# A change to a kernel

A Trainium2 kernel in raw Bass. Each change is traced through the code before it is run; then its result is given, and at the end why.

## The inputs

The reference program's inputs, by name, type and shape:

~~~text
L0_attn_x: float32 [8, 1024, 512]
L0_attn_Wq: float32 [512, 512]
L0_attn_bq: float32 [512]
L0_attn_Wk: float32 [512, 512]
L0_attn_bk: float32 [512]
L0_attn_Wv: float32 [512, 512]
L0_attn_bv: float32 [512]
L0_attn_Wo: float32 [512, 512]
L0_attn_bo: float32 [512]
L0_ffn_fast_b: float32 [16, 16]
L0_ffn_w_fc: float32 [2048, 512]
L0_ffn_w_proj: float32 [512, 2048]
L0_ffn_u: float32 [2048, 16]
L0_ffn_v: float32 [16, 512]
L0_ffn_gate: float32 []
~~~

## The kernel

This version passes the check below. Parts that the changes do not touch are left out, as marked.

~~~python
from contextlib import ExitStack
import concourse.bass as bass
from concourse import mybir
P = 128
BATCH, SEQ, D = 8, 1024, 512
HEADS, HD = 16, 32
HIDDEN, RANK = 2048, 16
WINDOW = 256
STEP = 256
TILES = STEP // P
PER_SEQ = SEQ // STEP
NSTEP = BATCH * PER_SEQ
KD = D // P
KH = HIDDEN // P
GROUP = P // HD
NGROUP = HEADS // GROUP
SLOTS = NGROUP * TILES * GROUP
NKC = WINDOW // P + 1
WIN = NKC * P
RING = 2 * STEP
ST = 3 * HD
HALF = GROUP * TILES // 2
KAPPA = 2.0 ** 15
QK_BITS = 11
LR = 6 * RANK
EXP_LN_SET = 6
EPS = 1e-5
XS = 2.0 ** 11
NEG = -1e38
F32, F16, BF16, U32 = mybir.dt.float32, mybir.dt.float16, mybir.dt.bfloat16, mybir.dt.uint32
ALU, ACT, AX = mybir.AluOpType, mybir.ActivationFunctionType, mybir.AxisListType
RADD, RMAX = bass.bass_isa.ReduceOp.add, bass.bass_isa.ReduceOp.max
A_STATS, A_NORM, XT_SLOT = {36: 0, 46: 1}, {38: 0, 48: 1}, {51: 0, 54: 1}
QK_SLOT = {27: (0, 0), 29: (0, 1), 31: (1, 0), 33: (1, 1), 39: (2, 0), 41: (2, 1), 47: (3, 0), 49: (3, 1)}
V_SLOT = {35: (0, 0), 37: (0, 1), 43: (1, 0), 45: (1, 1)}
QK_POS, V_POS = (2, 3, 5, 7), (4, 6)
STACK_SLOT = {21: 0, 29: 1, 37: 2, 45: 3}
X_SLOT = {24: 0}
XR_SLOT = {16: 0, 17: 1}
WO_SLOT = {18: (0, 0), 19: (0, 1), 21: (1, 0), 23: (1, 1)}
Y_NORM, B_STATS, B_NORM = {23: 0, 27: 1}, {25: 0, 29: 1}, {27: 0, 31: 1}
X2_SLOT = {28: 0, 32: 1}
Z_SLOT = {36: 0}
FF1_SLOT = {40 + 2 * m: m for m in range(8)}
FF2_PIECES = 4
FF2_SLOT = {56 + 2 * n: (n // 4, n % 4) for n in range(8)}
BEGIN, FIRST, DRAIN = -2, 5, 3
LAG_EXP, LAG_PARTS, LAG_SHIFT, LAG_PLACE = 1, 2, 3, 4
LAG_T, LAG_TEXP, LAG_MASK, LAG_PV, LAG_OT_HI, LAG_OT_LO = 12, 13, 14, 16, 17, 18
def need(eng, sem, value):
    if isinstance(value, int) and value <= 0:
        return
    eng.wait_ge(sem, value)
def settled_wait(eng, consts, sem, value):
    if not isinstance(value, int):
        value = eng.to_reg(value)
    eng.wait_ge(consts, 1)
    eng.wait_ge(sem, value)
class Iteration:
    def __init__(self, t, p):
        self.t, self.p = t, p
    def has(self, k):
        return not isinstance(self.t, int) or 0 <= self.t + k < NSTEP
    def step(self, k):
        return self.t + k, (self.p + k) % PER_SEQ
# ... lines 66 to 74 left out
def due(it, table, slot, lag, base):
    for back in range(3):
        entry = table.get(slot - lag + back * SLOTS)
        if entry is not None and it.has(base - back):
            yield (*it.step(base - back), entry)
def lagged(it, slot, lag):
    j = slot - lag
    back = 0 if j >= 0 else 1
    return (it.has(-back), *it.step(-back), j + back * SLOTS)
def block_of(j):
    return j // (TILES * GROUP), j // GROUP % TILES, j % GROUP
# ... lines 86 to 90 left out
def tiles_before(t, p):
    return t * 28 - (0, 12, 8, 4)[p]
def tiles_through(t, p, hg):
    if isinstance(t, int) and t < 0:
        return 0
    return tiles_before(t, p) + tile_of(p, 2 * GROUP * hg + 2 * GROUP - 1)[3] + 1
def batches_before(t, p):
    return t * 7 - (0, 3, 2, 1)[p]
def key_chunks(p, qc):
    c = p * TILES + qc
    return [(i, c - NKC + 1 + i) for i in range(NKC) if c - NKC + 1 + i >= 0]
def prepare(nc, A, W):
    with ExitStack() as ctx:
        def sb(name, shape, dt):
            return ctx.enter_context(nc.sbuf_tensor(name, shape, dt))
        def sem(name):
            return ctx.enter_context(nc.semaphore(name))
        NSTAGE = 6
        stage = [sb(f"stage{i}", [P, 4 * D], F32) for i in range(NSTAGE)]
        NS = 4
        s_hi = [sb(f"s_hi{i}", [P, 4 * D], F16) for i in range(NS)]
        s_lo = [sb(f"s_lo{i}", [P, 4 * D], F16) for i in range(NS)]
        junk = [sb(f"junk{i}", [P, 4 * D], F16) for i in range(2)]
        idb = sb("idb", [P, P], BF16)
        u_in = sb("u_in", [P, KH, RANK], F32)
        u_sc = sb("u_sc", [P, KH, RANK], F32)
        u_r = sb("u_r", [P, KH, RANK], F32)
        u_part = sb("u_part", [P, 3, KH, RANK], BF16)
# ... lines 119 to 144 left out
        ps = [ctx.enter_context(nc.psum_tensor(f"pp{i}", [P, 512], F32)) for i in range(4)]
# ... lines 146 to 148 left out
        s_pool = sem("pool_ready")
# ... lines 150 to 163 left out
        NW = 4
        def piece(n):
            return stage[n % NSTAGE][:, :]
        def wait_loaded(eng, n):
            eng.wait_ge(loaded[n % NSTAGE], 16 * (n // NSTAGE + 1))
        @block.sync
        def _(sp):
            for n, a in enumerate(src):
                if n == 2:
                    sp.dma_start(u_in[:], A["u"].rearrange("(m p) r -> p m r", p=P)).then_inc(s_small, 16)
                    sp.dma_start(v_in[:], A["v"]).then_inc(s_small, 16)
                    with nc.allow_non_contiguous_dma(reason="256 words"):
                        sp.dma_start(fbT[:], A["fast_b"].rearrange("a r -> r a")).then_inc(s_small, 16)
                        sp.dma_start(bqk[:, 0, :], A["bq"].rearrange("(c p) -> p c", p=P)).then_inc(s_small, 16)
                        sp.dma_start(bqk[:, 1, :], A["bk"].rearrange("(c p) -> p c", p=P)).then_inc(s_small, 16)
                    sp.dma_start(gate[:], A["gate"].rearrange("(a b) -> a b", a=1).to_broadcast([P, 1])).then_inc(s_small, 16)
                    sp.dma_start(W["bv"][:], A["bv"].rearrange("(a d) -> a d", a=1).to_broadcast([P, D])).then_inc(s_small, 16)
                    sp.dma_start(W["bo"][:], A["bo"].rearrange("(a d) -> a d", a=1).to_broadcast([P, D])).then_inc(s_small, 16)
                if n >= NSTAGE:
                    sp.wait_ge(s_hi_done, n - NSTAGE + 1)
                d = piece(n).rearrange("p (c i) -> p c i", c=a.shape[1])
                sp.dma_start(d, a).then_inc(loaded[n % NSTAGE], 16)
        @block.gpsimd
        def _(g):
            g.memset(W["idf"][:], 0.0)
            g.memset(W["mask"][:], 0.0)
            g.memset(W["one"][:], 1.0)
            g.memset(W["nhalf"][:], -0.5).then_inc(W["consts"], 1)
            g.memset(W["zsel"][:], -1.0)
            g.memset(W["ksel"][:], 0.0)
            g.memset(W["parts"][:], 0.0)
            g.memset(pow_ex[:], 0.5).then_inc(s_pool, 1)
            g.wait_ge(s_pool, 1)
            g.affine_select(out=W["idf"][:], in_=W["idf"][:], compare_op=ALU.not_equal, fill=1.0, base=0,
                            pattern=[[-1, P]], channel_multiplier=1)
            m0, m2 = W["mask"][:, 0:P], W["mask"][:, WIN - P:WIN]
            g.affine_select(out=m0, in_=m0, compare_op=ALU.is_gt, fill=NEG, base=0,
                            pattern=[[1, P]], channel_multiplier=-1)
            g.affine_select(out=m2, in_=m2, compare_op=ALU.is_ge, fill=NEG, base=0,
                            pattern=[[-1, P]], channel_multiplier=1)
            for col, group in ((0, 3), (1, 5)):
                zs = W["zsel"][:, col:col + 1]
                last = g.affine_select(out=zs, in_=zs, compare_op=ALU.is_ge, fill=0.0, base=-group * RANK,
                                       pattern=[[0, 1]], channel_multiplier=1)
            last.then_inc(s_pool, 1)
            g.wait_ge(s_pool, 2)
            g.tensor_copy(W["idh"][:], W["idf"][:])
            g.tensor_copy(idb[:], W["idf"][:]).then_inc(s_pool, 1)
            for part in range(2):
                last = g.affine_select(out=W["ksel"][:], in_=W["ksel"][:], compare_op=ALU.not_equal, fill=KAPPA,
                                       base=-ST - part * GROUP, pattern=[[-1, GROUP]], channel_multiplier=1)
                last.then_inc(s_ksel, 1)
                g.wait_ge(s_ksel, part + 1)
            for h in range(HEADS):
                r = h % GROUP
                last = g.tensor_copy(W["QK3"][ST:P, h, 1:, :].rearrange("p b n -> p (b n)"),
                                     W["ksel"][ST:P, r:r + 1].to_broadcast([P - ST, RING]))
            last.then_inc(s_ksel, 1)
            g.wait_ge(s_ksel, 3)
            for n, (c0, c1) in enumerate(((0, 2), (2, 4), (4, 9))):
                g.wait_ge(s_red, n + 1)
                g.partition_all_reduce(redA[:, c0:c1], red[:, c0:c1], P, RMAX).then_inc(s_red_all, 1)
            g.wait_ge(s_red, 4)
            g.partition_all_reduce(vss[:, 1:2], vss[:, 0:1], P, RADD).then_inc(s_red_all, 1)
            g.wait_ge(s_bounds, 1)
            g.tensor_tensor(pow_out[:], pow_in[:], pow_ex[:], ALU.pow).then_inc(s_red_all, 1)
# ... lines 230 to 232 left out
        T_JOB = jobs.index(("t1", 0, 0))
        S2_JOB = jobs.index("s2")
        def owner(n):
            return "act" if jobs[n][0] in ("t1", "t2") or (jobs[n][0] == "w" and n % 2) else "dve"
        def rank(n):
            return sum(owner(k) == owner(n) for k in range(n + 1))
# ... lines 239 to 266 left out
        def _(pe):
            pe.wait_ge(s_pool, 3)
            for n, job in enumerate(jobs):
                if n >= 4:
                    pe.wait_ge(s_ev[owner(n - 4)], rank(n - 4))
                b = ps[n % 4]
                bh = b[:, :].bitcast(F16)
                if job == "vp":
                    pe.wait_ge(dch, 1)
                    for k in range(KD):
                        last = pe.matmul(b[:, k * LR:(k + 1) * LR], v_in[:, k * P:(k + 1) * P], fb6[:],
                                         start=True, stop=True)
                elif job == "s2":
                    pe.wait_ge(s_red, 5)
                    for c in range(KD):
                        last = pe.transpose(b[:, c * P:(c + 1) * P], s2c[:, c:c + 1].to_broadcast([P, P]),
                                            W["idf"][:])
                elif job[0] == "t1":
                    _, n4, h = job
                    pe.wait_ge(s_hi_done, NW + n4 + 1)
                    for k in range(KD):
                        for mm in range(2):
                            m = 2 * h + mm
                            last = pe.transpose(bh[:, k * 256 + mm * P:k * 256 + mm * P + P],
                                                s_hi[n4 % NS][:, m * D + k * P:m * D + k * P + P], W["idh"][:])
                elif job[0] == "t2":
                    _, c, h = job
                    pe.wait_ge(s_hi_done, NW + 4 + c + 1)
                    for m in range(8):
                        last = pe.transpose(bh[:, m * P:m * P + P],
                                            s_hi[c % NS][:, (8 * h + m) * P:(8 * h + m + 1) * P], W["idh"][:])
                elif job[0] == "u":
                    h = job[1]
                    pe.wait_ge(s_red, 6)
                    bb = b[:, :].bitcast(BF16)
                    for m in range(8):
                        last = pe.transpose(bb[0:LR, m * P:m * P + P], u_stack[:, 8 * h + m, :], idb[:])
                else:
                    _, w, c = job
                    pe.wait_ge(s_hi_done, w + 1)
                    for part, t in enumerate((s_hi, s_lo)):
                        for k in range(KD):
                            last = pe.transpose(bh[:, (part * KD + k) * P:(part * KD + k + 1) * P],
                                                t[w % NS][:, c * D + k * P:c * D + k * P + P], W["idh"][:])
                last.then_inc(s_pt, 1)
        @block.scalar
        def _(act):
            act.add_instruction(mybir.InstLoadActFuncSet(act_func_set_id=EXP_LN_SET, engine=act.engine,
                                                         name=nc.get_next_instruction_name(), ins=[], outs=[]))
            for w in range(NW):
                act.wait_ge(s_scales, w // 2 + 1)
                act.activation(s_hi[w][:], piece(w), ACT.Identity, scale=sW[:, w:w + 1]).then_inc(s_act_hi, 1)
            for m in range(8):
                n = NW + m
                s, w = (s1, 4) if m < 4 else (s2, 1)
                c0 = w * (m % 4)
                if m < 2:
                    evacuate(act, "act", 4 * m, 4 * m + 4)
                if m == 2:
                    evacuate(act, "act", 8, 16)
                wait_loaded(act, n)
                if m >= 2:
                    act.wait_ge(s_sums, m - 1)
                for c in range(w):
                    cols = slice(c * 4 * D // w, (c + 1) * 4 * D // w)
                    ins = act.activation(junk[m % 2][:, cols], piece(n)[:, cols], ACT.Abs,
                                         accum_out=s[:, c0 + c:c0 + c + 1])
                ins.then_inc(s_sums, 1)
                if m >= 2:
                    evacuate(act, "act", T_JOB + 2 * (m - 2), T_JOB + 2 * (m - 1))
            evacuate(act, "act", T_JOB + 12, T_JOB + 16)
# ... lines 338 to 340 left out
            def then(ins, sem=dch):
                count[sem.name] = count.get(sem.name, 0) + 1
                ins.then_inc(sem, 1)
                v.wait_ge(sem, count[sem.name])
# ... lines 345 to 454 left out
def steps(nc, A, W, out):
    with ExitStack() as ctx:
        def sb(name, shape, dt):
            return ctx.enter_context(nc.sbuf_tensor(name, shape, dt))
        def bank(name):
            return ctx.enter_context(nc.psum_tensor(name, [P, 512], F32))
        def sem(name):
            return ctx.enter_context(nc.semaphore(name))
        xa = sb("xa", [P, TILES, D], F32)
        xT = sb("xT", [P, 2, KD, STEP], F16)
        qk32 = sb("qk32", [P, 2, 2, STEP], F32)
        qkp = sb("qkp", [P, NGROUP, 2, 2, STEP], F16)
        QK3 = W["QK3"]
        Q3, K3 = QK3[:, :, 0, :], QK3[:, :, 1:, :].rearrange("p h b n -> p h (b n)")
        V = sb("V", [P, SEQ // P, D], F32)
        NSM, NPT = 4, 8
        Sm = sb("Sm", [P, NSM, WIN], F32)
        nmax = sb("nmax", [P, 2, TILES * GROUP], F32)
        sums = sb("sums", [P, 2, TILES * GROUP], F32)
# ... lines 474 to 478 left out
        PT = sb("PT", [P, NPT, 3, P], F32)
        OT = sb("OT", [P, 2, NGROUP, STEP], F16)
        yb = sb("yb", [P, TILES, D], F32)
        x1 = sb("x1", [P, 2, TILES, D], F32)
        x2T = sb("x2T", [P, 2, KD, STEP], F16)
# ... lines 484 to 495 left out
        Ab, Cb = bank("Ab"), bank("Cb")
        SHIFT = slice(2 * WIN, 2 * WIN + STEP)
        def shift_rows(j):
            return Sb[j % 2][:, :].bitcast(F16)[ST:P, SHIFT]
        names = """xa_in0 xa_in1 a_st a_mv a_ve a_rs a_xn a_xh
            A_full A_free  qk_hi_done qk_lo_done stacked0 stacked1 stacked2 stacked3
            S_full S_done S_exp lse_done isum_done shift_cd shift_a shift_b parts_hi parts_done shift_full shift_done
            T_full T_exp T_masked PV_done OT_hi OT_lo
            xr_in0 xr_in1 y_st y_mv y_ve y_rs y_n x1_done b_st b_mv b_ve b_rs b_xn b_xh
            C_full C_free z_hi z_r1 z_mid z_done F_full0 F_full1 F_free0 F_free1 r2_hi r2_sq r2_lo
            c_st c_mv c_ve c_rs c_n c_out stored0 stored1""".split()
        M = {n: sem(n) for n in names}
        NA = 8
        NC = 5
        NF = 5
        def xrow(ap, t, i):
            if isinstance(t, int):
                r0 = t * STEP + i * P
                return ap[r0:r0 + P, :]
            return ap[bass.ds(t * STEP + i * P, P), :]
        block = ctx.enter_context(nc.Block())
        @block.sync
        def _(sp):
            def load_x(t, i):
                need(sp, M["A_full"], (t - 1) * NA + i + 1)
                sp.dma_start(xa[:, i, :], xrow(A["x"], t, i)).then_inc(M[f"xa_in{i}"], 16)
            def stack(t, p, hg):
                ring = 1 + p % (RING // STEP)
                used = tiles_through(t - 1, (p - 1) % PER_SEQ, hg)
                if not isinstance(used, int):
                    used = sp.to_reg(used)
                sp.wait_ge(M["qk_hi_done"], t * NGROUP + hg + 1)
                sp.wait_ge(M["qk_lo_done"], t * NGROUP + hg + 1)
                need(sp, M["T_full"], used)
                for r in range(GROUP):
                    pieces = qkp[r * HD:(r + 1) * HD, hg].rearrange("p w a n -> p (w a) n")
                    for term, (qpart, kpart) in enumerate(((0, 0), (0, 1), (1, 0))):
                        kplace = 2 + kpart
                        sp.dma_start(QK3[term * HD:(term + 1) * HD, hg * GROUP + r, 0:ring + 1:ring],
                                     pieces[:, qpart:kplace + 1:kplace - qpart]).then_inc(M[f"stacked{hg}"], 16)
            def body(it):
                for s in range(SLOTS):
                    for t, p, _ in due(it, X_SLOT, s, 0, 3):
                        for i in range(TILES):
                            load_x(t, i)
                    for t, p, hg in due(it, STACK_SLOT, s, 0, 1):
                        stack(t, p, hg)
                    for t, p, (i, piece) in due(it, FF2_SLOT, s, 6, -1):
                        if piece == FF2_PIECES - 1:
                            sp.wait_ge(M["c_out"], t * TILES + i + 1)
                            sp.dma_start(xrow(out, t, i), yc[:, i, :]).then_inc(M[f"stored{i}"], 16)
                    for t, p, i in due(it, XR_SLOT, s, 0, -1):
                        need(sp, M["c_out"], (t - 2) * TILES + i + 1)
                        sp.dma_start(x1[:, p % 2, i, :], xrow(A["x"], t, i)).then_inc(M[f"xr_in{i}"], 16)
            for i in range(TILES):
                load_x(0, i)
            run_iterations(sp, body)
            for i in range(TILES):
                sp.wait_ge(M[f"stored{i}"], 16 * NSTEP)
        @block.tensor
        def _(pe):
# ... lines 557 to 598 left out
            def weighted_values(t, p, hg, half):
                n = tile_of(p, 8 * hg + half * GROUP + GROUP - 1)[3]
                pe.wait_ge(M["T_masked"], tiles_before(t, p) + n + 1)
                first = half == 0 or p == 0
                if first:
                    need(pe, M["OT_lo"], t * NGROUP + hg)
                pe.wait_ge(M["A_free"], t * NA + V_POS[1] + 1)
                c0 = (p - 1 + half) * TILES
                spans = ((c0 + 1, 1, 0, STEP), (c0, 0, 0, P)) if half == 0 else ((c0, 0, 0, STEP), (c0 + 1, 2, P, P))
                for k, (c, blk, q0, width) in enumerate(spans):
                    for r in range(GROUP):
                        h = hg * GROUP + r
                        src = PT[:, (n - GROUP + 1 + r) % NPT].rearrange("p b n -> p (b n)")
                        mm = pe.matmul(Ob[r * HD:(r + 1) * HD, q0:q0 + width], V[:, c, h * HD:(h + 1) * HD],
                                       src[:, blk * P:blk * P + width], start=(first and k == 0),
                                       stop=(half == 1 and k == 1), skip_group_check=True)
                mm.then_inc(M["PV_done"], 1)
            def product3(outp, a, b):
                n = 0
                for pa, pb in ((0, 0), (0, 1), (1, 0)):
                    for k in range(KD):
                        mm = pe.matmul(outp, a(pa, k), b(pb, k), start=(n == 0), stop=(n == 3 * KD - 1),
                                       skip_group_check=True)
                        n += 1
                return mm
            def a_transposes(t, i):
                need(pe, M["A_free"], t * NA + i)
                pe.wait_ge(M["a_xn"], t * TILES + i + 1)
                for k in range(KD):
                    mm = pe.transpose(Ab[:, k * P:(k + 1) * P], xa[:, i, k * P:(k + 1) * P], W["idf"][:])
                mm.then_inc(M["A_full"], 1)
            def values(t, i, half):
                if half == 0:
                    need(pe, M["A_free"], t * NA + V_POS[i])
                cols = slice(half * D // 2, (half + 1) * D // 2)
                mm = product3(Ab[:, cols], lambda a, k: xT[:, a, k, i * P:(i + 1) * P],
                              lambda a, k: W["w"][:, 2, a, k, cols])
                if half == 1:
                    mm.then_inc(M["A_full"], 1)
            def queries_keys(t, hg, w):
                if w == 0:
                    need(pe, M["A_free"], t * NA + QK_POS[hg])
                mm = product3(Ab[:, w * STEP:(w + 1) * STEP],
                              lambda a, k: W["w"][:, w, a, k, hg * P:(hg + 1) * P],
                              lambda a, k: xT[:, a, k, :])
                if w == 1:
                    mm.then_inc(M["A_full"], 1)
            def out_projection(t, i, half):
                if half == 0:
                    need(pe, M["z_r1"], t)
                    need(pe, M["C_free"], t * (NC - 1) + i)
                pe.wait_ge(M["OT_hi"], (t + 1) * NGROUP)
                pe.wait_ge(M["OT_lo"], (t + 1) * NGROUP)
                cols = slice(half * D // 2, (half + 1) * D // 2)
                mm = product3(Cb[:, cols], lambda a, k: OT[:, a, k, i * P:(i + 1) * P],
                              lambda a, k: W["w"][:, 3, a, k, cols])
                if half == 1:
                    mm.then_inc(M["C_full"], 1)
            def c_transposes(t, i):
                need(pe, M["C_free"], t * (NC - 1) + 2 + i)
                pe.wait_ge(M["b_xn"], t * TILES + i + 1)
                for k in range(KD):
                    mm = pe.transpose(Cb[:, k * P:(k + 1) * P], yb[:, i, k * P:(k + 1) * P], W["idf"][:])
                mm.then_inc(M["C_full"], 1)
            def low_rank(t):
                pe.wait_ge(M["C_free"], t * (NC - 1) + 2 * TILES)
                mm = product3(Cb[0:LR, 0:STEP], lambda a, k: W["v"][:, a, k, :], lambda a, k: x2T[:, a, k, :])
                mm.then_inc(M["C_full"], 1)
            def hidden(t, m):
                b = m % 2
                need(pe, M[f"F_free{b}"], t * NF + m // 2)
                for half in range(2):
                    mc = 2 * m + half
                    for k in range(KD):
                        for part in range(2):
                            pe.matmul(Fb[b][:, half * STEP:(half + 1) * STEP],
                                      W["t1"][:, k, mc * P:(mc + 1) * P], x2T[:, part, k, :],
                                      start=(half == 0 and k == 0 and part == 0), stop=False,
                                      skip_group_check=True)
            def hidden_low_rank(t, m):
                if m == 0:
                    pe.wait_ge(M["z_done"], t + 1)
                b = m % 2
                for half in range(2):
                    mc = 2 * m + half
                    mm = pe.matmul(Fb[b][:, half * STEP:(half + 1) * STEP], W["u"][:, mc * P:(mc + 1) * P],
                                   z6[:], start=False, stop=True, skip_group_check=True)
                mm.then_inc(M[f"F_full{b}"], 1)
# ... lines 687 to 701 left out
            def body(it):
                for s in range(SLOTS):
# ... lines 704 to 710 left out
                        weighted_values(t, p, i // 8, i // GROUP % 2)
                    for t, p, m in due(it, FF1_SLOT, s, 1, -1):
                        hidden_low_rank(t, m)
                    for t, p, i in due(it, XT_SLOT, s, 0, 3):
                        a_transposes(t, i)
                    for t, p, (i, half) in due(it, V_SLOT, s, 0, 2):
                        values(t, i, half)
                    for t, p, (hg, w) in due(it, QK_SLOT, s, 0, 2):
                        queries_keys(t, hg, w)
                    for t, p, (i, half) in due(it, WO_SLOT, s, 0, -1):
                        out_projection(t, i, half)
                    for t, p, i in due(it, X2_SLOT, s, 0, -1):
                        c_transposes(t, i)
                    for t, p, _ in due(it, Z_SLOT, s, 0, -1):
                        low_rank(t)
                    for t, p, m in due(it, FF1_SLOT, s, 0, -1):
# ... lines 727 to 734 left out
        def _(act):
# ... lines 736 to 756 left out
            def out_hi(t, p, hg):
                act.wait_ge(M["PV_done"], batches_before(t, p) + (2 * hg + 2 if p else hg + 1))
                need(act, M["C_full"], (t - 1) * NC + 2)
                act.activation(OT[:, 0, hg, :], Ob[:, 0:STEP], ACT.Copy).then_inc(M["OT_hi"], 1)
            def a_hi(t, i):
                act.wait_ge(M["A_full"], t * NA + i + 1)
                act.activation(xT[:, 0, :, i * P:(i + 1) * P], Ab[:, :].rearrange("p (k n) -> p k n", k=KD),
                               ACT.Copy).then_inc(M["a_xh"], 1)
            def qk_bias(t, hg):
                act.wait_ge(M["A_full"], t * NA + QK_POS[hg] + 1)
                need(act, M["qk_hi_done"], t * NGROUP + hg - 1)
                need(act, M["qk_lo_done"], t * NGROUP + hg - 1)
                act.activation(qk32[:, hg % 2, 0], Ab[:, 0:STEP], ACT.Identity, bias=W["bqs"][:, 0, hg:hg + 1],
                               scale=W["c"][:, 0:1])
                act.activation(qk32[:, hg % 2, 1], Ab[:, STEP:2 * STEP], ACT.Identity,
                               bias=W["bqs"][:, 1, hg:hg + 1], scale=W["c"][:, 1:2]).then_inc(M["A_free"], 1)
            def b_hi(t, i):
                act.wait_ge(M["C_full"], t * NC + 2 + i + 1)
                need(act, M["F_full1"], t * NF - 1)
                act.activation(x2T[:, 0, :, i * P:(i + 1) * P], Cb[:, :].rearrange("p (k n) -> p k n", k=KD),
                               ACT.Copy).then_inc(M["b_xh"], 1)
            def z_first(t):
                act.wait_ge(M["C_full"], t * NC + 5)
                act.activation(z_h[:], Cb[0:LR, 0:STEP], ACT.Copy).then_inc(M["z_hi"], 1)
            def z_second(t):
                act.wait_ge(M["z_r1"], t + 1)
                act.activation(z_m[:], z_r[:], ACT.Copy).then_inc(M["z_mid"], 1)
            def relu(t, m):
                b = m % 2
                act.wait_ge(M[f"F_full{b}"], t * NF + m // 2 + 1)
                need(act, M["r2_sq"], t * (KH // 2) + m - 1)
                for half in range(2):
                    ins = act.activation(r32[:, b, half * STEP:(half + 1) * STEP],
                                         Fb[b][:, half * STEP:(half + 1) * STEP], ACT.Relu,
                                         scale=W["c1"][:, 2 * m + half:2 * m + half + 1])
                ins.then_inc(M[f"F_free{b}"], 1)
            def square_hi(t, m):
                act.wait_ge(M[f"F_free{m % 2}"], t * NF + m // 2 + 1)
                need(act, M["F_full1"], t * NF)
                act.activation(r2[:, 0, 2 * m:2 * m + 2, :].rearrange("p m n -> p (m n)"), r32[:, m % 2],
                               ACT.Square).then_inc(M["r2_hi"], 1)
            def body(it):
                for s in range(SLOTS):
# ... lines 800 to 808 left out
                        relu(t, m)
                    for t, p, m in due(it, FF1_SLOT, s, 3, -1):
                        square_hi(t, m)
                    for t, p, i in due(it, XT_SLOT, s, 1, 3):
                        a_hi(t, i)
                    for t, p, i in due(it, X2_SLOT, s, 1, -1):
                        b_hi(t, i)
                    for t, p, (hg, w) in due(it, QK_SLOT, s, 1, 2):
                        if w == 1:
# ... lines 818 to 827 left out
        def _(v):
            def masked_scores(t, p, j):
                hg, qc, r = block_of(j)
                c0 = key_chunks(p, qc)[0][0] * P
                need(v, M["S_exp"], t * SLOTS + j - NSM + 1)
                if j % 8 == 0:
                    need(v, M["shift_a"], t * NGROUP + hg - 1)
                settled_wait(v, W["consts"], M["S_full"], t * SLOTS + j + 1)
                v.tensor_tensor_reduce(Sm[:, j % NSM, c0:WIN], Sb[j % 2][:, c0:WIN], W["mask"][:, c0:WIN],
                                       W["c"][:, 3:4], 3e38, ALU.add, ALU.min,
                                       nmax[:, hg % 2, j % 8:j % 8 + 1]).then_inc(M["S_done"], 1)
# ... lines 839 to 843 left out
            def out_lo(t, hg):
                v.wait_ge(M["OT_hi"], t * NGROUP + hg + 1)
                v.tensor_tensor(OT[:, 1, hg, :], Ob[:, 0:STEP], OT[:, 0, hg, :], ALU.subtract).then_inc(M["OT_lo"], 1)
            def ln_stats(k, row, x, n):
                v.bn_stats(lnst[:, row, :], x).then_inc(M[k + "_st"], 1)
                settled_wait(v, W["consts"], M[k + "_st"], n + 1)
                v.bn_aggr(lnmv[:, row, :], lnst[:, row, :]).then_inc(M[k + "_mv"], 1)
                v.wait_ge(M[k + "_mv"], n + 1)
# ... lines 852 to 857 left out
            def a_norm(t, i):
                n = t * TILES + i
                v.wait_ge(M["a_rs"], n + 1)
                v.tensor_scalar(xa[:, i, :], xa[:, i, :], lnmv[:, 0, 0:1], lnrs[:, 0, 0:1], ALU.subtract,
                                ALU.mult).then_inc(M["a_xn"], 1)
            def a_lo(t, i):
                v.wait_ge(M["a_xh"], t * TILES + i + 1)
                v.tensor_tensor(xT[:, 1, :, i * P:(i + 1) * P], Ab[:, :].rearrange("p (k n) -> p k n", k=KD),
                                xT[:, 0, :, i * P:(i + 1) * P], ALU.subtract).then_inc(M["A_free"], 1)
            def v_evacuate(t, p, i):
                v.wait_ge(M["A_full"], t * NA + V_POS[i] + 1)
                need(v, M["PV_done"], batches_before(t, p) - 16)
                v.scalar_tensor_tensor(V[:, p * TILES + i, :], Ab[:, :], W["c"][:, 2:3], W["bv"][:],
                                       ALU.mult, ALU.add).then_inc(M["A_free"], 1)
            def qk_hi(t, hg):
                v.wait_ge(M["A_free"], t * NA + QK_POS[hg] + 1)
                need(v, M[f"stacked{hg}"], t * 3 * GROUP * 16)
                v.tensor_copy(qkp[:, hg, :, 0], qk32[:, hg % 2]).then_inc(M["qk_hi_done"], 1)
            def y_evacuate(t, i):
                v.wait_ge(M["C_full"], t * NC + i + 1)
                need(v, M["C_full"], (t - 1) * NC + TILES + i + 1)
                v.scalar_tensor_tensor(yb[:, i], Cb[:, :], W["c"][:, 4:5], W["bo"][:], ALU.mult,
                                       ALU.add).then_inc(M["C_free"], 1)
            def y_stats(t, i):
                n = t * TILES + i
                v.wait_ge(M["C_free"], t * (NC - 1) + i + 1)
                ln_stats("y", 1, yb[:, i], n)
                v.tensor_scalar(lnve[:, 1, :], lnmv[:, 1, 1:2], EPS, None, ALU.add).then_inc(M["y_ve"], 1)
            def y_norm(t, i):
                n = t * TILES + i
                v.wait_ge(M["y_rs"], n + 1)
                v.tensor_scalar(yb[:, i], yb[:, i], lnmv[:, 1, 0:1], lnrs[:, 1, 0:1], ALU.subtract,
                                ALU.mult).then_inc(M["y_n"], 1)
# ... lines 891 to 896 left out
            def b_norm(t, p, i):
                n = t * TILES + i
                v.wait_ge(M["b_rs"], n + 1)
                v.tensor_scalar(yb[:, i], x1[:, p % 2, i, :], lnmv[:, 2, 0:1], lnrs[:, 2, 0:1], ALU.subtract,
                                ALU.mult).then_inc(M["b_xn"], 1)
            def b_lo(t, i):
                v.wait_ge(M["b_xh"], t * TILES + i + 1)
                v.tensor_tensor(x2T[:, 1, :, i * P:(i + 1) * P], Cb[:, :].rearrange("p (k n) -> p k n", k=KD),
                                x2T[:, 0, :, i * P:(i + 1) * P], ALU.subtract).then_inc(M["C_free"], 1)
            def z_rest(t):
                v.wait_ge(M["z_hi"], t + 1)
                need(v, M["z_done"], t)
                v.scalar_tensor_tensor(z_r[:], z_h[:], W["zsel"][0:LR, 0:1], Cb[0:LR, 0:STEP], ALU.mult,
                                       ALU.add).then_inc(M["z_r1"], 1)
# ... lines 911 to 920 left out
            def c_evacuate(t, i):
                v.wait_ge(M[f"F_full{i}"], (t + 1) * NF)
                need(v, M[f"stored{i}"], t * 16)
                v.tensor_tensor(yc[:, i, :], Fb[i][:, :], W["s2"][:], ALU.mult).then_inc(M[f"F_free{i}"], 1)
# ... lines 925 to 934 left out
            def body(it):
                for s in range(SLOTS):
# ... lines 937 to 939 left out
                    for t, p, (i, half) in due(it, V_SLOT, s, 1, 2):
                        if half == 1:
                            v_evacuate(t, p, i)
                    for t, p, i in due(it, XT_SLOT, s, 2, 3):
                        a_lo(t, i)
                    for t, p, i in due(it, X2_SLOT, s, 2, -1):
                        b_lo(t, i)
                    for t, p, (i, half) in due(it, WO_SLOT, s, 1, -1):
                        if half == 1:
# ... lines 949 to 988 left out
            def rstd(k, row, n):
                g.wait_ge(M[k + "_ve"], n + 1)
                g.tensor_tensor(lnrs[:, row, 0:1], lnve[:, row, :], W["nhalf"][:], ALU.pow).then_inc(M[k + "_rs"], 1)
# ... lines 992 to 1012 left out
                settled_wait(g, W["consts"], M["T_exp"], tiles_before(t, p) + n + 1)
# ... lines 1014 to 1020 left out
            def qk_lo(t, hg):
                g.wait_ge(M["qk_hi_done"], t * NGROUP + hg + 1)
                g.tensor_tensor(qkp[:, hg, :, 1], qk32[:, hg % 2], qkp[:, hg, :, 0],
                                ALU.subtract).then_inc(M["qk_lo_done"], 1)
# ... lines 1025 to 1028 left out
                g.tensor_tensor(x1[:, p % 2, i, :], yb[:, i], x1[:, p % 2, i, :], ALU.add).then_inc(M["x1_done"], 1)
# ... lines 1030 to 1033 left out
            def second_residual(t, p, i):
                n = t * TILES + i
                g.wait_ge(M["c_n"], n + 1)
                g.tensor_tensor(yc[:, i, :], yc[:, i, :], x1[:, p % 2, i, :], ALU.add).then_inc(M["c_out"], 1)
# ... lines 1038 to 1066 left out
def build(nc, A, out):
    with ExitStack() as ctx:
        def sb(name, shape, dt):
            return ctx.enter_context(nc.sbuf_tensor(name, shape, dt))
        W = {
# ... lines 1072 to 1076 left out
            "bo": sb("bo_rows", [P, D], F32), "bv": sb("bv_rows", [P, D], F32),
            "s2": sb("s2_rows", [P, D], F32),
            "mask": sb("mask", [P, WIN], F32),
            "idf": sb("idf", [P, P], F32), "idh": sb("idh", [P, P], F16),
            "nhalf": sb("nhalf", [P, 1], F32), "one": sb("one", [P, 1], F32), "zsel": sb("zsel", [P, 2], F32),
            "c": sb("scales", [P, 14], F32), "c1": sb("c1", [P, KH], F32),
            "bqs": sb("bqs", [P, 2, KD], F32),
# ... lines 1084 to 1086 left out
            "consts": ctx.enter_context(nc.semaphore("consts_ready")),
# ... lines 1088 to 1090 left out
def kernel(**inputs):
# ... lines 1092 to 1096 left out
    for name, a in inputs.items():
# ... lines 1098 to 1104 left out
        A[short] = nc.dram_tensor(f"in_{short}", a.shape, mybir.dt.from_np(a.dtype), kind="ExternalInput").ap()
    out = nc.dram_tensor("out_0", (BATCH * SEQ, D), F32, kind="ExternalOutput").ap()
# ... lines 1107 to 1110 left out
~~~

## The check

Each version is built for the chip and then run in the instruction-level simulator with its race detector on. The run must end, and the outputs must be finite and agree with the reference within bounds. A version can fail by a data race, a semaphore race, a deadlock, NaN or inf, wrong values, a read of memory that it has not written, or a refusal by the build. The simulator fills memory that was never written with NaN and refuses most reads of bytes that still belong to an earlier tile. The race detector takes semaphore waits and drains, with what follows from them, as order. Queue order serves between TensorE's matmuls and transposes, except in the row-tile case below; on another engine it does not order a compute instruction's write after an earlier compute instruction's read, whatever the distance. It also counts as data races, when nothing orders them, two engines on one PSUM bank and 32-partition quadrant, reads included; two matmuls from different row tiles of one tiling mode into one bank and quadrant; and two Pool instructions in which different Q7 cores both read or both write the same 16 partitions, the cores being counted from each operand's start partition. A wait on an engine's compute instruction covers its earlier compute instructions. Most reads of SBUF or PSUM bytes last written under another tensor's name are refused, padding included.

## Change 1, to the kernel above

~~~diff
--- before.py
+++ after.py
@@ -30,20 +30,20 @@
 F32, F16, BF16, U32 = mybir.dt.float32, mybir.dt.float16, mybir.dt.bfloat16, mybir.dt.uint32
 ALU, ACT, AX = mybir.AluOpType, mybir.ActivationFunctionType, mybir.AxisListType
 RADD, RMAX = bass.bass_isa.ReduceOp.add, bass.bass_isa.ReduceOp.max
-A_STATS, A_NORM, XT_SLOT = {36: 0, 46: 1}, {38: 0, 48: 1}, {51: 0, 54: 1}
+A_STATS, A_NORM, A_SPLIT = {36: 0, 46: 1}, {38: 0, 48: 1}, {48: 0, 52: 1}
 QK_SLOT = {27: (0, 0), 29: (0, 1), 31: (1, 0), 33: (1, 1), 39: (2, 0), 41: (2, 1), 47: (3, 0), 49: (3, 1)}
 V_SLOT = {35: (0, 0), 37: (0, 1), 43: (1, 0), 45: (1, 1)}
-QK_POS, V_POS = (2, 3, 5, 7), (4, 6)
-STACK_SLOT = {21: 0, 29: 1, 37: 2, 45: 3}
+QK_POS, V_POS = (0, 1, 3, 5), (2, 4)
+STACK_SLOT = {22: 0, 31: 1, 38: 2, 45: 3}
 X_SLOT = {24: 0}
 XR_SLOT = {16: 0, 17: 1}
 WO_SLOT = {18: (0, 0), 19: (0, 1), 21: (1, 0), 23: (1, 1)}
 Y_NORM, B_STATS, B_NORM = {23: 0, 27: 1}, {25: 0, 29: 1}, {27: 0, 31: 1}
-X2_SLOT = {28: 0, 32: 1}
-Z_SLOT = {36: 0}
-FF1_SLOT = {40 + 2 * m: m for m in range(8)}
+B_SPLIT = {28: 0, 32: 1}
+Z_SLOT = {37: 0}
+FF1_SLOT = {42 + 2 * m: m for m in range(8)}
 FF2_PIECES = 4
-FF2_SLOT = {56 + 2 * n: (n // 4, n % 4) for n in range(8)}
+FF2_SLOT = {58 + 2 * n: (n // 4, n % 4) for n in range(8)}
 BEGIN, FIRST, DRAIN = -2, 5, 3
 LAG_EXP, LAG_PARTS, LAG_SHIFT, LAG_PLACE = 1, 2, 3, 4
 LAG_T, LAG_TEXP, LAG_MASK, LAG_PV, LAG_OT_HI, LAG_OT_LO = 12, 13, 14, 16, 17, 18
@@ -112,6 +112,7 @@
         s_lo = [sb(f"s_lo{i}", [P, 4 * D], F16) for i in range(NS)]
         junk = [sb(f"junk{i}", [P, 4 * D], F16) for i in range(2)]
         idb = sb("idb", [P, P], BF16)
+        idf = sb("idf", [P, P], F32)
         u_in = sb("u_in", [P, KH, RANK], F32)
         u_sc = sb("u_sc", [P, KH, RANK], F32)
         u_r = sb("u_r", [P, KH, RANK], F32)
@@ -185,7 +186,7 @@
                 sp.dma_start(d, a).then_inc(loaded[n % NSTAGE], 16)
         @block.gpsimd
         def _(g):
-            g.memset(W["idf"][:], 0.0)
+            g.memset(idf[:], 0.0)
             g.memset(W["mask"][:], 0.0)
             g.memset(W["one"][:], 1.0)
             g.memset(W["nhalf"][:], -0.5).then_inc(W["consts"], 1)
@@ -194,7 +195,7 @@
             g.memset(W["parts"][:], 0.0)
             g.memset(pow_ex[:], 0.5).then_inc(s_pool, 1)
             g.wait_ge(s_pool, 1)
-            g.affine_select(out=W["idf"][:], in_=W["idf"][:], compare_op=ALU.not_equal, fill=1.0, base=0,
+            g.affine_select(out=idf[:], in_=idf[:], compare_op=ALU.not_equal, fill=1.0, base=0,
                             pattern=[[-1, P]], channel_multiplier=1)
             m0, m2 = W["mask"][:, 0:P], W["mask"][:, WIN - P:WIN]
             g.affine_select(out=m0, in_=m0, compare_op=ALU.is_gt, fill=NEG, base=0,
@@ -207,8 +208,8 @@
                                        pattern=[[0, 1]], channel_multiplier=1)
             last.then_inc(s_pool, 1)
             g.wait_ge(s_pool, 2)
-            g.tensor_copy(W["idh"][:], W["idf"][:])
-            g.tensor_copy(idb[:], W["idf"][:]).then_inc(s_pool, 1)
+            g.tensor_copy(W["idh"][:], idf[:])
+            g.tensor_copy(idb[:], idf[:]).then_inc(s_pool, 1)
             for part in range(2):
                 last = g.affine_select(out=W["ksel"][:], in_=W["ksel"][:], compare_op=ALU.not_equal, fill=KAPPA,
                                        base=-ST - part * GROUP, pattern=[[-1, GROUP]], channel_multiplier=1)
@@ -280,7 +281,7 @@
                     pe.wait_ge(s_red, 5)
                     for c in range(KD):
                         last = pe.transpose(b[:, c * P:(c + 1) * P], s2c[:, c:c + 1].to_broadcast([P, P]),
-                                            W["idf"][:])
+                                            idf[:])
                 elif job[0] == "t1":
                     _, n4, h = job
                     pe.wait_ge(s_hi_done, NW + n4 + 1)
@@ -461,13 +462,14 @@
         def sem(name):
             return ctx.enter_context(nc.semaphore(name))
         xa = sb("xa", [P, TILES, D], F32)
+        xs = sb("xs", [P, 2, D], F16)
         xT = sb("xT", [P, 2, KD, STEP], F16)
         qk32 = sb("qk32", [P, 2, 2, STEP], F32)
         qkp = sb("qkp", [P, NGROUP, 2, 2, STEP], F16)
         QK3 = W["QK3"]
         Q3, K3 = QK3[:, :, 0, :], QK3[:, :, 1:, :].rearrange("p h b n -> p h (b n)")
         V = sb("V", [P, SEQ // P, D], F32)
-        NSM, NPT = 4, 8
+        NSM, NPT = 3, 8
         Sm = sb("Sm", [P, NSM, WIN], F32)
         nmax = sb("nmax", [P, 2, TILES * GROUP], F32)
         sums = sb("sums", [P, 2, TILES * GROUP], F32)
@@ -497,16 +499,16 @@
         SHIFT = slice(2 * WIN, 2 * WIN + STEP)
         def shift_rows(j):
             return Sb[j % 2][:, :].bitcast(F16)[ST:P, SHIFT]
-        names = """xa_in0 xa_in1 a_st a_mv a_ve a_rs a_xn a_xh
+        names = """xa_in0 xa_in1 a_st a_mv a_ve a_rs a_xn a_xh a_xl xT_in0 xT_in1 x2T_in0 x2T_in1
             A_full A_free  qk_hi_done qk_lo_done stacked0 stacked1 stacked2 stacked3
             S_full S_done S_exp lse_done isum_done shift_cd shift_a shift_b parts_hi parts_done shift_full shift_done
             T_full T_exp T_masked PV_done OT_hi OT_lo
-            xr_in0 xr_in1 y_st y_mv y_ve y_rs y_n x1_done b_st b_mv b_ve b_rs b_xn b_xh
+            xr_in0 xr_in1 y_st y_mv y_ve y_rs y_n x1_done b_st b_mv b_ve b_rs b_xn b_xh b_xl
             C_full C_free z_hi z_r1 z_mid z_done F_full0 F_full1 F_free0 F_free1 r2_hi r2_sq r2_lo
             c_st c_mv c_ve c_rs c_n c_out stored0 stored1""".split()
         M = {n: sem(n) for n in names}
-        NA = 8
-        NC = 5
+        NA = 6
+        NC = 3
         NF = 5
         def xrow(ap, t, i):
             if isinstance(t, int):
@@ -517,8 +519,26 @@
         @block.sync
         def _(sp):
             def load_x(t, i):
-                need(sp, M["A_full"], (t - 1) * NA + i + 1)
+                need(sp, M["a_xl"], (t - 1) * TILES + i + 1)
                 sp.dma_start(xa[:, i, :], xrow(A["x"], t, i)).then_inc(M[f"xa_in{i}"], 16)
+            def turn_x(t, i):
+                split, used = t * TILES + i + 1, t * NA
+                if not isinstance(t, int):
+                    split, used = sp.to_reg(split), sp.to_reg(used)
+                sp.wait_ge(W["consts"], 1)
+                sp.wait_ge(M["a_xl"], split)
+                need(sp, M["A_full"], used)
+                sp.dma_start(xT[:, :, :, i * P:(i + 1) * P].rearrange("p a k n -> p (a k) n"),
+                             xs[:].rearrange("p a d -> p (a d)"), transpose=True).then_inc(M[f"xT_in{i}"], 16)
+            def turn_x2(t, i):
+                split, used = t * TILES + i + 1, t * NF - 1
+                if not isinstance(t, int):
+                    split, used = sp.to_reg(split), sp.to_reg(used)
+                sp.wait_ge(W["consts"], 1)
+                sp.wait_ge(M["b_xl"], split)
+                need(sp, M["F_full1"], used)
+                sp.dma_start(x2T[:, :, :, i * P:(i + 1) * P].rearrange("p a k n -> p (a k) n"),
+                             xs[:].rearrange("p a d -> p (a d)"), transpose=True).then_inc(M[f"x2T_in{i}"], 16)
             def stack(t, p, hg):
                 ring = 1 + p % (RING // STEP)
                 used = tiles_through(t - 1, (p - 1) % PER_SEQ, hg)
@@ -538,6 +558,10 @@
                     for t, p, _ in due(it, X_SLOT, s, 0, 3):
                         for i in range(TILES):
                             load_x(t, i)
+                    for t, p, i in due(it, A_SPLIT, s, 2, 3):
+                        turn_x(t, i)
+                    for t, p, i in due(it, B_SPLIT, s, 2, -1):
+                        turn_x2(t, i)
                     for t, p, hg in due(it, STACK_SLOT, s, 0, 1):
                         stack(t, p, hg)
                     for t, p, (i, piece) in due(it, FF2_SLOT, s, 6, -1):
@@ -621,15 +645,10 @@
                                        skip_group_check=True)
                         n += 1
                 return mm
-            def a_transposes(t, i):
-                need(pe, M["A_free"], t * NA + i)
-                pe.wait_ge(M["a_xn"], t * TILES + i + 1)
-                for k in range(KD):
-                    mm = pe.transpose(Ab[:, k * P:(k + 1) * P], xa[:, i, k * P:(k + 1) * P], W["idf"][:])
-                mm.then_inc(M["A_full"], 1)
             def values(t, i, half):
                 if half == 0:
                     need(pe, M["A_free"], t * NA + V_POS[i])
+                    pe.wait_ge(M[f"xT_in{i}"], (t + 1) * 16)
                 cols = slice(half * D // 2, (half + 1) * D // 2)
                 mm = product3(Ab[:, cols], lambda a, k: xT[:, a, k, i * P:(i + 1) * P],
                               lambda a, k: W["w"][:, 2, a, k, cols])
@@ -638,6 +657,8 @@
             def queries_keys(t, hg, w):
                 if w == 0:
                     need(pe, M["A_free"], t * NA + QK_POS[hg])
+                    pe.wait_ge(M["xT_in0"], (t + 1) * 16)
+                    pe.wait_ge(M["xT_in1"], (t + 1) * 16)
                 mm = product3(Ab[:, w * STEP:(w + 1) * STEP],
                               lambda a, k: W["w"][:, w, a, k, hg * P:(hg + 1) * P],
                               lambda a, k: xT[:, a, k, :])
@@ -646,7 +667,7 @@
             def out_projection(t, i, half):
                 if half == 0:
                     need(pe, M["z_r1"], t)
-                    need(pe, M["C_free"], t * (NC - 1) + i)
+                    need(pe, M["C_free"], t * TILES + i)
                 pe.wait_ge(M["OT_hi"], (t + 1) * NGROUP)
                 pe.wait_ge(M["OT_lo"], (t + 1) * NGROUP)
                 cols = slice(half * D // 2, (half + 1) * D // 2)
@@ -654,14 +675,10 @@
                               lambda a, k: W["w"][:, 3, a, k, cols])
                 if half == 1:
                     mm.then_inc(M["C_full"], 1)
-            def c_transposes(t, i):
-                need(pe, M["C_free"], t * (NC - 1) + 2 + i)
-                pe.wait_ge(M["b_xn"], t * TILES + i + 1)
-                for k in range(KD):
-                    mm = pe.transpose(Cb[:, k * P:(k + 1) * P], yb[:, i, k * P:(k + 1) * P], W["idf"][:])
-                mm.then_inc(M["C_full"], 1)
             def low_rank(t):
-                pe.wait_ge(M["C_free"], t * (NC - 1) + 2 * TILES)
+                pe.wait_ge(M["C_free"], (t + 1) * TILES)
+                pe.wait_ge(M["x2T_in0"], (t + 1) * 16)
+                pe.wait_ge(M["x2T_in1"], (t + 1) * 16)
                 mm = product3(Cb[0:LR, 0:STEP], lambda a, k: W["v"][:, a, k, :], lambda a, k: x2T[:, a, k, :])
                 mm.then_inc(M["C_full"], 1)
             def hidden(t, m):
@@ -711,16 +728,12 @@
                         weighted_values(t, p, i // 8, i // GROUP % 2)
                     for t, p, m in due(it, FF1_SLOT, s, 1, -1):
                         hidden_low_rank(t, m)
-                    for t, p, i in due(it, XT_SLOT, s, 0, 3):
-                        a_transposes(t, i)
                     for t, p, (i, half) in due(it, V_SLOT, s, 0, 2):
                         values(t, i, half)
                     for t, p, (hg, w) in due(it, QK_SLOT, s, 0, 2):
                         queries_keys(t, hg, w)
                     for t, p, (i, half) in due(it, WO_SLOT, s, 0, -1):
                         out_projection(t, i, half)
-                    for t, p, i in due(it, X2_SLOT, s, 0, -1):
-                        c_transposes(t, i)
                     for t, p, _ in due(it, Z_SLOT, s, 0, -1):
                         low_rank(t)
                     for t, p, m in due(it, FF1_SLOT, s, 0, -1):
@@ -759,9 +772,12 @@
                 need(act, M["C_full"], (t - 1) * NC + 2)
                 act.activation(OT[:, 0, hg, :], Ob[:, 0:STEP], ACT.Copy).then_inc(M["OT_hi"], 1)
             def a_hi(t, i):
-                act.wait_ge(M["A_full"], t * NA + i + 1)
-                act.activation(xT[:, 0, :, i * P:(i + 1) * P], Ab[:, :].rearrange("p (k n) -> p k n", k=KD),
-                               ACT.Copy).then_inc(M["a_xh"], 1)
+                act.wait_ge(M["a_xn"], t * TILES + i + 1)
+                if i == 0:
+                    need(act, M["x2T_in1"], (t - 3) * 16)
+                else:
+                    act.wait_ge(M["xT_in0"], (t + 1) * 16)
+                act.activation(xs[:, 0, :], xa[:, i, :], ACT.Copy).then_inc(M["a_xh"], 1)
             def qk_bias(t, hg):
                 act.wait_ge(M["A_full"], t * NA + QK_POS[hg] + 1)
                 need(act, M["qk_hi_done"], t * NGROUP + hg - 1)
@@ -771,12 +787,14 @@
                 act.activation(qk32[:, hg % 2, 1], Ab[:, STEP:2 * STEP], ACT.Identity,
                                bias=W["bqs"][:, 1, hg:hg + 1], scale=W["c"][:, 1:2]).then_inc(M["A_free"], 1)
             def b_hi(t, i):
-                act.wait_ge(M["C_full"], t * NC + 2 + i + 1)
-                need(act, M["F_full1"], t * NF - 1)
-                act.activation(x2T[:, 0, :, i * P:(i + 1) * P], Cb[:, :].rearrange("p (k n) -> p k n", k=KD),
-                               ACT.Copy).then_inc(M["b_xh"], 1)
+                act.wait_ge(M["b_xn"], t * TILES + i + 1)
+                if i == 0:
+                    act.wait_ge(M["xT_in1"], (min(t + 4, NSTEP) if isinstance(t, int) else t + 4) * 16)
+                else:
+                    act.wait_ge(M["x2T_in0"], (t + 1) * 16)
+                act.activation(xs[:, 0, :], yb[:, i], ACT.Copy).then_inc(M["b_xh"], 1)
             def z_first(t):
-                act.wait_ge(M["C_full"], t * NC + 5)
+                act.wait_ge(M["C_full"], (t + 1) * NC)
                 act.activation(z_h[:], Cb[0:LR, 0:STEP], ACT.Copy).then_inc(M["z_hi"], 1)
             def z_second(t):
                 act.wait_ge(M["z_r1"], t + 1)
@@ -809,9 +827,9 @@
                         relu(t, m)
                     for t, p, m in due(it, FF1_SLOT, s, 3, -1):
                         square_hi(t, m)
-                    for t, p, i in due(it, XT_SLOT, s, 1, 3):
+                    for t, p, i in due(it, A_SPLIT, s, 0, 3):
                         a_hi(t, i)
-                    for t, p, i in due(it, X2_SLOT, s, 1, -1):
+                    for t, p, i in due(it, B_SPLIT, s, 0, -1):
                         b_hi(t, i)
                     for t, p, (hg, w) in due(it, QK_SLOT, s, 1, 2):
                         if w == 1:
@@ -862,8 +880,7 @@
                                 ALU.mult).then_inc(M["a_xn"], 1)
             def a_lo(t, i):
                 v.wait_ge(M["a_xh"], t * TILES + i + 1)
-                v.tensor_tensor(xT[:, 1, :, i * P:(i + 1) * P], Ab[:, :].rearrange("p (k n) -> p k n", k=KD),
-                                xT[:, 0, :, i * P:(i + 1) * P], ALU.subtract).then_inc(M["A_free"], 1)
+                v.tensor_tensor(xs[:, 1, :], xa[:, i, :], xs[:, 0, :], ALU.subtract).then_inc(M["a_xl"], 1)
             def v_evacuate(t, p, i):
                 v.wait_ge(M["A_full"], t * NA + V_POS[i] + 1)
                 need(v, M["PV_done"], batches_before(t, p) - 16)
@@ -875,12 +892,11 @@
                 v.tensor_copy(qkp[:, hg, :, 0], qk32[:, hg % 2]).then_inc(M["qk_hi_done"], 1)
             def y_evacuate(t, i):
                 v.wait_ge(M["C_full"], t * NC + i + 1)
-                need(v, M["C_full"], (t - 1) * NC + TILES + i + 1)
                 v.scalar_tensor_tensor(yb[:, i], Cb[:, :], W["c"][:, 4:5], W["bo"][:], ALU.mult,
                                        ALU.add).then_inc(M["C_free"], 1)
             def y_stats(t, i):
                 n = t * TILES + i
-                v.wait_ge(M["C_free"], t * (NC - 1) + i + 1)
+                v.wait_ge(M["C_free"], t * TILES + i + 1)
                 ln_stats("y", 1, yb[:, i], n)
                 v.tensor_scalar(lnve[:, 1, :], lnmv[:, 1, 1:2], EPS, None, ALU.add).then_inc(M["y_ve"], 1)
             def y_norm(t, i):
@@ -901,8 +917,7 @@
                                 ALU.mult).then_inc(M["b_xn"], 1)
             def b_lo(t, i):
                 v.wait_ge(M["b_xh"], t * TILES + i + 1)
-                v.tensor_tensor(x2T[:, 1, :, i * P:(i + 1) * P], Cb[:, :].rearrange("p (k n) -> p k n", k=KD),
-                                x2T[:, 0, :, i * P:(i + 1) * P], ALU.subtract).then_inc(M["C_free"], 1)
+                v.tensor_tensor(xs[:, 1, :], yb[:, i], xs[:, 0, :], ALU.subtract).then_inc(M["b_xl"], 1)
             def z_rest(t):
                 v.wait_ge(M["z_hi"], t + 1)
                 need(v, M["z_done"], t)
@@ -940,9 +955,9 @@
                     for t, p, (i, half) in due(it, V_SLOT, s, 1, 2):
                         if half == 1:
                             v_evacuate(t, p, i)
-                    for t, p, i in due(it, XT_SLOT, s, 2, 3):
+                    for t, p, i in due(it, A_SPLIT, s, 1, 3):
                         a_lo(t, i)
-                    for t, p, i in due(it, X2_SLOT, s, 2, -1):
+                    for t, p, i in due(it, B_SPLIT, s, 1, -1):
                         b_lo(t, i)
                     for t, p, (i, half) in due(it, WO_SLOT, s, 1, -1):
                         if half == 1:
@@ -1077,7 +1092,7 @@
             "bo": sb("bo_rows", [P, D], F32), "bv": sb("bv_rows", [P, D], F32),
             "s2": sb("s2_rows", [P, D], F32),
             "mask": sb("mask", [P, WIN], F32),
-            "idf": sb("idf", [P, P], F32), "idh": sb("idh", [P, P], F16),
+            "idh": sb("idh", [P, P], F16),
             "nhalf": sb("nhalf", [P, 1], F32), "one": sb("one", [P, 1], F32), "zsel": sb("zsel", [P, 2], F32),
             "c": sb("scales", [P, 14], F32), "c1": sb("c1", [P, KH], F32),
             "bqs": sb("bqs", [P, 2, KD], F32),
~~~

### Trace

1. Hunks in the order of the diff.
   - Slot tables: XT_SLOT becomes A_SPLIT {48, 52} and X2_SLOT becomes B_SPLIT {28, 32}. QK_POS is (0,1,3,5) and V_POS is (2,4). STACK, Z, FF1 and FF2 slots move.
   - prepare: `idf` moves from W to a local tensor of 512 bytes per partition; its memset, select, copies and transpose operand follow.
   - steps: `xs` [P,2,D] F16 is new, and NSM goes 4 to 3 with `Sm[:, NSM, WIN]`.
   - Semaphores: a_xl, b_xl, xT_in0/1 and x2T_in0/1 are new. NA goes 8 to 6 and NC 5 to 3.
   - SP: load_x waits a_xl; turn_x and turn_x2 are new DMA transposes out of xs; the body calls them at lag 2.
   - PE: a_transposes and c_transposes go; values, queries_keys and low_rank wait on the DMAs; C_free counts in units of TILES.
   - ACT: a_hi and b_hi write xs[:,0] from xa and yb; z_first counts in NC.
   - DVE: a_lo and b_lo write xs[:,1]; y_evacuate drops one C_full wait.
   - W loses idf.

2. Space in steps: xs adds 2*512*2 = 2048 bytes. Sm loses 384*4 = 1536 and idf loses 512. The net change is 0. In prepare idf moves from W to the local scope, also net 0.

3. Does prepare initialise the local idf before use? The memset is followed by `g.wait_ge(s_pool, 1)`, then the select, `s_pool` 2 and the copies. PE starts with `pe.wait_ge(s_pool, 3)`. Both removed transposes were the printed step users of `W["idf"]`. This closes.

4. Transpose legality: the DMA is issued from SP, which is HWDGE; it is 2-byte, its destination is SBUF, and it has 128 partitions and 8 blocks of 128 columns. Destination starts are multiples of 256 bytes within xT, and `(a k)` merges because a steps KD*STEP. The Trainium skill's DMA page says two transposing streams corrupt each other; both transposes here come from SP, one stream.

5. Order of xs users. SLOTS = 4*2*4 = 32. In iteration T: slot 0 is b(T-2,1), slot 16 is a(T+2,0), slot 20 is a(T+2,1), slot 28 is b(T-1,0).
   - a(t,0) follows b(t-4,1), whose DMA brings x2T_in1 to (t-3)*16: `need(act, M["x2T_in1"], (t - 3) * 16)` matches.
   - b(t,0) follows a(t+3,1), count (t+4)*16, capped by min at NSTEP: it matches.
   - i=1 waits the i=0 DMA.
   - a_lo waits a_xh, so the write of xs[:,1] inherits ACT's DMA wait. A DMA follows a_xl, so a_hi's overwrite follows a_lo's read. Closed.

6. xT reuse: turn_x(t,i) waits `A_full` >= t*6. Step t-1 has four QK groups and two V groups, so all its readers are finished. Positions in slot order: QK0 at 29 is 0, QK1 at 33 is 1, V0 at 37 is 2, QK2 at 41 is 3, V1 at 45 is 4, QK3 at 49 is 5. The constants agree. A_free rises six times per step (four qk_bias, two v_evacuate).

7. x2T reuse: F_full1 rises 4 times by hidden_low_rank, and NF = 5 counts the fifth from ff_out (left out). t*5-1 means m=7 of step t-1 is complete. hidden_low_rank(t-1,7) is at slot 57, i.e. slot 25 of T=t+1; turn_x2(t,0) comes at slot 30. There is no cycle.

8. Cb and yb: C_full is 3 per step and C_free 2. out_projection(t,0) keeps `z_r1` >= t, so the low-rank product has been read. Does y_evacuate(t+1,i) overwrite yb while b_hi or b_lo(t,i) reads it? C_full from out_projection(t+1) follows low_rank(t) on PE (slot 5 before slot 18 of T=t+2). low_rank waited x2T_in0 and x2T_in1, whose DMAs waited b_xl. Both reads are covered, without using DVE queue order.

9. xa: load_x(t,i) waits a_xl of step t-1, tile i. That increment follows a_lo's read and, through a_xh, ACT's read. Closed.

10. Stack waits: for hg0 at slot 22, the T tiles of the previous step end at 7+12 = 19. hg1: 27 before 31. hg2: 35 before 38. hg3: 43 before 45. SP is not stuck there. FF2's last store is at slot 78 = slot 14 with back 2, inside `range(3)`. XR at slots 16 and 17 needs c_out, with that store at 14. Closed.

11. NSM = 3: does the Sm ring still match its wait? `Sm[:, j % NSM, c0:WIN]` uses j local to the step, while the wait is `need(v, M["S_exp"], t * SLOTS + j - NSM + 1)`, a count over all steps. Within a step, j=3 writes slot 0 and waits 32t+1, which is exp of j=0: correct. Across steps, 32 % 3 = 2, so the ring restarts out of phase:
    - step t, j=29, 30, 31 use slots 2, 0, 1;
    - step t+1, j=0 writes slot 0, last used by j=30, whose exponential is count 32t+31. The wait is 32(t+1)+0-2 = 32t+30, one short;
    - j=1 writes slot 1, last used by j=31, count 32t+32. The wait is 32t+31, one short;
    - j=2 writes slot 2, last used by j=29, and waits 32t+32: safe.
    With t=0 these are waits of 30 and 31 where 31 and 32 are needed. With NSM = 4, 32 % 4 = 0 and the counts agreed.

12. Does another line order ACT's read of slot 0 before this write? For j=0 the DVE also waits shift_a 4(t+1)-1, which concerns groups 0 to 2 of step t, not tile 30. `S_full` 32(t+1)+1 comes from PE; the reader of Sb[0] is masked_scores on DVE, so freeing that bank needs S_done rather than S_exp. exponentials is at lag 1: tile 30 runs on ACT in slot 31, tile 31 in slot 0. The split handshakes tie ACT to DVE at slots 17, 21, 29 and 1, and qk_bias for hg0 is in slot 30, before the slot-31 exponential. For j=0 none covers it. For j=1 the slot-0 b_hi reaches DVE through a_lo-like b_lo at slot 1, whose place relative to masked_scores is in left-out lines.

13. The bodies of exponentials, scores and parts of the loops are left out, so an indirect ordering there cannot be seen. The printed S_exp formula is evidently the wait meant to guard this ring. The columns overlap also at p=0, where c0 = 256 and j=30 used columns up to WIN. The first pair is masked_scores(1,0) against the exponential of (0,30).

14. Weighing: the xs handshakes, counts and transposes close. The Sm ring wraps out of phase at each step boundary, and DVE may overwrite a tile that ACT has still to read. The race detector should report that pair before any value comparison. The forecast is a data race in SBUF on Sm.

Verdict before the run: it fails with a data race (chance of passing: 10 in 100).

### Result

The version failed with a data race.

~~~text
RaceCondition: Single-core race (core 0)
WRITE(Sm) without proper synchronization with prior op WRITE(Sm) which is Activation instruction #118, but this WRITE is only synchronized with Activation instructions through #117.
Prior Instruction I-11800 : ACT Activation wait:S[S_done]>=31 out=[dt.float32@Sm_set+128:[[1152, 128], [1, 256]], dt.float32@sums_set+14:[[16, 128], [1, 1]]] in=[dt.float32@Sm_set+128:[[1152, 128], [1, 256]], dt.float32@nmax_set+14:[[16, 128], [1, 1]], -1, 0] func=ActivationFunctionType.Exp  update:S[S_exp]++1
Current Instruction I-16049 : DVE TENSOR_TENSOR_REDUCE_ADD_MIN wait:S[S_full]>=33 out=[dt.float32@Sm_set:[[1152, 128], [1, 384]], dt.float32@nmax_set:[[16, 128], [1, 1]]] in=[dt.float32@S0_set:[[512, 128], [1, 384]], dt.float32@mask_set:[[384, 128], [1, 384]], 300000000000000000000000000000000000000, dt.float32@scales_set+3:[[14, 128], [1, 1]]] isa_opcode=174 verify=True op_name=TENSOR_TENSOR_REDUCE_ADD_MIN rd1_en=True subdim=0 shape=CustomDveShape.TTSS imm2=0.0 row=1 perf_max=0 stateful=False 
~~~

## Trying a fix

Step 11 found it. The prior instruction, `S_done` >= 31, is the exponential of tile 30 at t=0; the current one, `S_full` >= 33, is `masked_scores(1, 0)`. It waits `S_exp` 30, not 31. The wait must count the slot's true last user across the step boundary.

~~~diff
--- before.py
+++ after.py
@@ -848,5 +848,6 @@
                 hg, qc, r = block_of(j)
                 c0 = key_chunks(p, qc)[0][0] * P
-                need(v, M["S_exp"], t * SLOTS + j - NSM + 1)
+                last = j - NSM if j >= NSM else (j - SLOTS) % NSM - NSM
+                need(v, M["S_exp"], t * SLOTS + last + 1)
                 if j % 8 == 0:
                     need(v, M["shift_a"], t * NGROUP + hg - 1)
~~~

For j = 0, 1, 2 `last` is -2, -1, -3, so the waits become 32t-1, 32t and 32t-2, exactly tiles 30, 31 and 29 of the step before. Later tiles keep their counts, and no space is added. The exponential of tile 31 runs one slot before tile 1's scores, so a cycle is unlikely. The main risk is a later fault in the split and transpose handshakes, which this early race may have hidden. Chance of passing: 72 in 100.

The patched version passed the check.

The run confirms that the three new counts order `Sm` reuse at the step boundary and that no further fault shows in the simulator; the patched version was not run on a chip. The patch cures the fault, keeps three slots and gives up no part of the change. The wait at j = 2 falls from 32t to 32t-2, but j = 1 has already waited for 32t. The forecast's order of tile 31's exponential rests partly on left-out bodies.

## Why change 1 failed

With four slots, 32 % 4 = 0, so the formula `t * SLOTS + j - NSM + 1` named the slot's previous occupant across a step boundary as well as inside a step.

The architecture page of the Trainium skill says engines run in parallel and synchronize only through semaphores. A chip could therefore mix a tile's exponentials with new scores (not run).

The deciding rule comes from the code's ring arithmetic: the wait must cover the slot's real previous user.

The trace in hindsight. Step 11 decided it, and its counts hold. The message adds that the exponential also writes `Sm` in place, so the reported conflict is write against write, besides the read that step 14 named. Step 13 named the right pair but gave tile 30 the wrong start: its `qc` is 1, so `c0` is 128 at p = 0, as the message's offset shows; the columns still overlap. Steps 12 and 13 left indirect ordering open because `exponentials` and parts of the loops are left out. "only synchronized with Activation instructions through #117" settles that for j = 0. The j = 1 pair was not reported, though the patched version corrects its count too. The patched version keeps the transposes through `xs` and their waits, so the closures in steps 4 to 9 agree with its pass.

To carry over. When a ring's depth changes and its slot index restarts each step, check that the depth divides the tiles per step. Otherwise recompute the first waits after the step boundary from the slot's actual previous user.
